# A change to a kernel

A Trainium2 kernel in Tile for eight cores. Each change is traced through the code before it is run; then its result is given, and at the end why.

## The inputs

From the reference program:

~~~python
kernel_name = 'mk_seq_preln_d1_jaxref_r4_335a24'
~~~

The reference program's inputs, by name, type and shape, before any split over the cores:

~~~text
L0_attn_x: bfloat16 [8, 1024, 256]
L0_attn_ln_g: bfloat16 [256]
L0_attn_ln_b: bfloat16 [256]
L0_attn_W_in: bfloat16 [1024, 256]
L0_attn_conv_w: bfloat16 [512, 4]
L0_attn_conv_b: bfloat16 [512]
L0_attn_W_xp: bfloat16 [48, 512]
L0_attn_W_dt: bfloat16 [512, 16]
L0_attn_b_dt: bfloat16 [512]
L0_attn_A_log: bfloat16 [512, 16]
L0_attn_D: bfloat16 [512]
L0_attn_W_out: bfloat16 [256, 512]
L0_ffn_router_w: bfloat16 [256, 8]
L0_ffn_router_b: bfloat16 [8]
L0_ffn_we_gate: bfloat16 [8, 256, 256]
L0_ffn_we_up: bfloat16 [8, 256, 256]
L0_ffn_we_down: bfloat16 [8, 256, 256]
~~~

## The kernel

This version passes the check below.

~~~python
from contextlib import ExitStack
from concourse import bass, masks, mybir
BF = mybir.dt.bfloat16
F32 = mybir.dt.float32
FH = mybir.dt.float16
U32 = mybir.dt.uint32
I32 = mybir.dt.int32
ALU = mybir.AluOpType
AF = mybir.ActivationFunctionType
ET = mybir.EngineType
EPS = 1e-5
CHUNKS = [(0, 256), (256, 512), (768, 256)]
NDA = 8
WARM = 7
LIMIT = {"S": 2.0, "G": 3.5, "T": 3.0}
RELEASE = "release"
class Meter:
    def __init__(self):
        self.t = {"V": 0.0, "S": 0.0, "G": 0.0, "T": 0.0}
        self.act = None
    def backlog(self, e):
        return self.t[e] - self.t["V"]
    def settle(self):
        for e in "SGT":
            self.t[e] = max(self.t[e], self.t["V"] - 0.3)
    def cost(self, e, op, args, kw):
        out = args[0] if args else kw["out"]
        shape = list(out.shape)
        n = 1
        for d in shape[1:]:
            n *= d
        if e == "S":
            c = 0.19 + n / 1200.0
            f = kw.get("func", args[2] if len(args) > 2 and op == "activation" else None)
            kind = {AF.Silu: "silu", AF.Softplus: "softplus", AF.Exp: "exp"}.get(f)
            if kind and kind != self.act:
                self.act = kind
                c += 1.28
            return c
        if e == "G":
            return 0.06 + n * 0.00198
        if e == "T":
            return 0.02 + n * 0.00055 * (4 if args[1].dtype == F32 else 1)
        if op == "tensor_tensor_scan":
            return 0.07 + n * 0.00209
        slow = any(getattr(a, "dtype", None) == F32 and len(getattr(a, "shape", ())) > 1 and a.shape[-1] > 1 for a in args)
        return 0.07 + n * (0.00104 if slow else 0.00052)
class Metered:
    def __init__(self, eng, key, meter):
        self.eng, self.key, self.meter = eng, key, meter
    def __getattr__(self, op):
        f = getattr(self.eng, op)
        if op in ("dma_start",) or not callable(f):
            return f
        def call(*args, **kw):
            self.meter.t[self.key] += self.meter.cost(self.key, op, args, kw)
            return f(*args, **kw)
        return call
def input_shard_spec():
    return {"L0_attn_x": (("core_a", "core_b", "hbm"), None, None)}
def kernel(tc, ins, outs):
    nc = tc.nc
    mt = Meter()
    V, S, G, T_ = (Metered(e, k, mt) for e, k in ((nc.vector, "V"), (nc.scalar, "S"), (nc.gpsimd, "G"), (nc.tensor, "T")))
    SY = nc.sync
    x_d = ins["L0_attn_x"]
    out = outs[0]
    NCH = len(CHUNKS)
    with ExitStack() as es:
        cst = es.enter_context(tc.sbuf_pool(name="cst", bufs=1))
        ch = es.enter_context(tc.sbuf_pool(name="ch", bufs=1))
        wk = es.enter_context(tc.sbuf_pool(name="wk", bufs=2))
        drp = es.enter_context(tc.tile_pool(name="drp", bufs=2, space=bass.MemoryType.DRAM))
        pb = es.enter_context(tc.psum_pool(name="pb", bufs=2))
        py = es.enter_context(tc.psum_pool(name="py", bufs=1))
        pf = es.enter_context(tc.psum_pool(name="pf", bufs=2))
        pk = es.enter_context(tc.psum_pool(name="pk", bufs=2))
        pa = es.enter_context(tc.psum_pool(name="pa", bufs=1))
        es.enter_context(tc.manual_schedule(engines={ET.Activation, ET.PE, ET.DVE, ET.Pool}))
        def ct(ci, shape, dt_, name, m=2):
            return ch.tile(shape, dt_, name=name, tag=f"{name}_{ci % m}", bufs=1)
        xt = cst.tile([128, 8, 256], BF, name="xt")
        xv = x_d[0, :, :].rearrange("(b p) d -> p b d", p=128)
        nb0 = CHUNKS[0][1] // 128
        SY.dma_start(out=xt[:, 0:nb0, :], in_=xv[:, 0:nb0, :])
        w_in = ch.tile([128, 8, 256], BF, name="w_in", tag="ev")
        wiv = ins["L0_attn_W_in"][:, :].rearrange("(a p) d -> p a d", p=128)
        cw = cst.tile([128, 4, 4], BF, name="cw")
        S.dma_start(out=cw[:], in_=ins["L0_attn_conv_w"][:, :].rearrange("(a p) k -> p a k", p=128))
        S.dma_start(out=w_in[:, 0:4, :], in_=wiv[:, 0:4, :])
        def colload(name, key, n):
            t = cst.tile([128, n], BF, name=name)
            SY.dma_start(out=t[:], in_=ins[key][:].rearrange("(a p) -> p a", p=128))
            return t
        lng_b = colload("lng_b", "L0_attn_ln_g", 2)
        lnb_b = colload("lnb_b", "L0_attn_ln_b", 2)
        cb_b = colload("cb_b", "L0_attn_conv_b", 4)
        S.dma_start(out=w_in[:, 4:8, :], in_=wiv[:, 4:8, :])
        wxp = cst.tile([48, 512], BF, name="wxp")
        SY.dma_start(out=wxp[:], in_=ins["L0_attn_W_xp"][:, :])
        wdt = cst.tile([128, 4, 16], BF, name="wdt")
        S.dma_start(out=wdt[:], in_=ins["L0_attn_W_dt"][:, :].rearrange("(a p) r -> p a r", p=128))
        alog = cst.tile([128, 4, 16], BF, name="alog")
        S.dma_start(out=alog[:], in_=ins["L0_attn_A_log"][:, :].rearrange("(a p) r -> p a r", p=128))
        bdt_b = colload("bdt_b", "L0_attn_b_dt", 4)
        Dp_b = colload("Dp_b", "L0_attn_D", 4)
        SY.dma_start(out=xt[:, nb0:8, :], in_=xv[:, nb0:8, :])
        w_out = ch.tile([128, 2, 512], BF, name="w_out", tag="x2n")
        SY.dma_start(out=w_out[:], in_=ins["L0_attn_W_out"][:, :].rearrange("(a p) e -> p a e", p=128))
        rw = cst.tile([128, 2, 8], BF, name="rw")
        SY.dma_start(out=rw[:], in_=ins["L0_ffn_router_w"][:, :].rearrange("(a p) e -> p a e", p=128))
        rb = cst.tile([128, 8], BF, name="rb")
        SY.dma_start(out=rb[:], in_=ins["L0_ffn_router_b"][:].unsqueeze(0).broadcast_to([128, 8]))
        wg = cst.tile([128, 8, 2, 256], BF, name="wg")
        wu = cst.tile([128, 8, 2, 256], BF, name="wu")
        wd = cst.tile([128, 8, 2, 256], BF, name="wd")
        idb = cst.tile([128, 128], BF, name="idb")
        masks.make_identity(nc, idb[:])
        mhalf = cst.tile([128, 8], F32, name="mhalf")
        V.memset(mhalf[:], -0.5)
        ebase = cst.tile([128, 64], F32, name="ebase")
        V.memset(ebase[:], 2.718281828459045)
        scr = cst.tile([128, 1], F32, name="scr")
        S.activation(scr[:], mhalf[:, 0:1], AF.Silu)
        stt = cst.tile([128, 8, 6], F32, name="stt")
        mvt = cst.tile([128, 8, 2], F32, name="mvt")
        smt = cst.tile([128, 7, 8], F32, name="smt")
        idh = cst.tile([128, 128], FH, name="idh")
        idf = cst.tile([128, 128], F32, name="idf")
        mk = cst.tile([128, 128, 2], FH, name="mk")
        sel = cst.tile([8, 8, 128], FH, name="sel")
        iota8 = cst.tile([128, 8], F32, name="iota8")
        rbf = cst.tile([128, 8], F32, name="rbf")
        rwf = cst.tile([128, 2, 8], F32, name="rwf")
        woT = cst.tile([128, 4, 256], BF, name="woT")
        wu4 = cst.tile([128, 2, 4, 4, 128], FH, name="wu4")
        wxT = cst.tile([128, 4, 48], BF, name="wxT")
        wdT = cst.tile([16, 512], BF, name="wdT")
        wzT = cst.tile([128, 2, 512], BF, name="wzT")
        dgD = cst.tile([128, 4, 128], BF, name="dgD")
        nA = cst.tile([128, 4, 16], F32, name="nA")
        cols = cst.tile([128, 16], F32, name="cols")
        lng, lnb, cb, bdt, Dp = cols[:, 0:2], cols[:, 2:4], cols[:, 4:8], cols[:, 8:12], cols[:, 12:16]
        cwf = cst.tile([128, 4, 4], F32, name="cwf")
        hst = cst.tile([128, 2, 4, 16], F32, name="hst")
        carry = set()
        wc = cst.tile([128, 2, 4, 16], F32, name="wc")
        wcb = cst.tile([128, 2, 4, 16], BF, name="wcb")
        def rsq(o, i, n):
            t = ch.tile([128, n], F32, name="rsqt", bufs=2)
            V.tensor_scalar(t[:], i, EPS, None, ALU.add)
            G.tensor_tensor(o, t[:], mhalf[:, 0:n], ALU.pow)
        def stats(bs, be):
            n = be - bs
            for b in range(bs, be):
                V.bn_stats(stt[:, b, :], xt[:, b, :])
            for b in range(bs, be):
                V.bn_aggr(mvt[:, b, :], stt[:, b, :])
            m, v = mvt[:, bs:be, 0], mvt[:, bs:be, 1]
            r1, q, g, sc, r1p, nmr, nms = (smt[:, i, bs:be] for i in range(7))
            rsq(r1, v, n)
            yield
            V.tensor_tensor(q, v, r1, ALU.mult)
            V.tensor_tensor(q, q, r1, ALU.mult)
            rsq(g, q, n)
            yield
            V.tensor_tensor(sc, r1, g, ALU.mult)
            V.tensor_scalar(r1p, r1, 1.0, None, ALU.add)
            V.scalar_tensor_tensor(nmr, m, -1.0, r1, ALU.mult, ALU.mult)
            V.scalar_tensor_tensor(nms, m, -1.0, sc, ALU.mult, ALU.mult)
        state = {}
        def vg():
            return G if mt.backlog("G") < 1.0 else V
        def evac():
            return S.copy if mt.backlog("S") < 0.4 else V.tensor_copy
        rr = [0]
        def pft(shape, dt_):
            return pf.tile(shape, dt_, name="pft")
        def pkt(shape, dt_):
            return pk.tile(shape, dt_, name="pkt")
        def any_t(shape, dt_):
            rr[0] += 1
            return (pft if rr[0] % 2 else pkt)(shape, dt_)
        def dgw_make(a, eng):
            t = wk.tile([128, 4, 128], BF, name="dgw", tag="hc", bufs=5)
            for k in range(4):
                if eng is S:
                    S.activation(t[:, k, :], idb[:], AF.Copy, scale=cwf[:, a, k : k + 1])
                else:
                    eng.tensor_scalar(t[:, k, :], idb[:], cwf[:, a, k : k + 1], None, ALU.mult)
            return t
        def wfold(a, dgw):
            for kd in range(2):
                p = any_t([128, 512], F32)
                T_.matmul(p[:], w_in[:, a, kd * 128 : (kd + 1) * 128], dgw[:], start=True, stop=True)
                dst = wu4[:, kd, a, :, :]
                if kd == 0:
                    S.copy(dst, p[:].rearrange("p (k e) -> p k e", k=4))
                else:
                    V.tensor_copy(dst, p[:].rearrange("p (k e) -> p k e", k=4))
        def prep_x():
            V.tensor_copy(cb, cb_b[:])
            p = any_t([128, 4, 48], BF)
            for a in range(4):
                T_.transpose(p[:, a, :], wxp[:, a * 128 : (a + 1) * 128], idb[0:48, 0:48])
            V.tensor_copy(wxT[:], p[:])
            p = any_t([16, 512], BF)
            for a in range(4):
                T_.transpose(p[:, a * 128 : (a + 1) * 128], wdt[:, a, :], idb[:])
            V.tensor_copy(wdT[:], p[:])
            V.tensor_copy(bdt, bdt_b[:])
        def prep_z():
            for kd in range(2):
                p = any_t([128, 512], BF)
                for a in range(4):
                    T_.transpose(p[:, a * 128 : (a + 1) * 128], w_in[:, 4 + a, kd * 128 : (kd + 1) * 128], idb[:])
                V.tensor_copy(wzT[:, kd, :], p[:])
        def prep_g():
            G.tensor_copy(mk[:], idb[:].unsqueeze(2).broadcast_to([128, 128, 2]))
            G.tensor_copy(nA[:], alog[:])
            G.tensor_tensor(nA[:].rearrange("p a n -> p (a n)"), ebase[:], nA[:].rearrange("p a n -> p (a n)"), ALU.pow)
            G.tensor_scalar(nA[:], nA[:], -1.0, None, ALU.mult)
            G.tensor_copy(Dp, Dp_b[:])
            for a in range(4):
                G.tensor_scalar(dgD[:, a, :], idb[:], Dp[:, a : a + 1], None, ALU.mult)
        def prep_late():
            for t, k in ((wg, "L0_ffn_we_gate"), (wu, "L0_ffn_we_up"), (wd, "L0_ffn_we_down")):
                SY.dma_start(out=t[:], in_=ins[k][:, :, :].rearrange("e (a p) f -> p e a f", p=128))
            yield
            for hh in range(2):
                p = pft([128, 4, 128], BF)
                for a in range(4):
                    T_.transpose(p[:, a, :], w_out[:, hh, a * 128 : (a + 1) * 128], idb[:])
                yield
                S.copy(woT[:, :, hh * 128 : (hh + 1) * 128], p[:])
                yield
            masks.make_identity(nc, idf[:])
            i8 = cst.tile([128, 8], I32, name="iota8i")
            G.iota(i8[:], pattern=[[1, 8]], base=0, channel_multiplier=0)
            yield
            V.tensor_copy(iota8[:], i8[:])
            V.tensor_copy(rbf[:], rb[:])
            V.tensor_copy(rwf[:], rw[:])
            V.tensor_copy(sel[:], idb[0:8, 0:8].unsqueeze(2).broadcast_to([8, 8, 128]))
            yield
        def front(ci, pro=False):
            t0, T = CHUNKS[ci]
            nb = T // 128
            b0 = t0 // 128
            ptile = any_t if pro else pft
            xh = ch.tile([128, nb, 256], FH, name="xh")
            res = ct(ci, [128, nb, 256], FH, "res", 3)
            xn = ct(ci, [128, 2, T + 3], FH, "xn")
            state[ci, "xn"], state[ci, "res"] = xn, res
            if ci == 0:
                V.memset(xn[:, :, 0:3], 0.0)
            else:
                po = state[ci - 1, "xn"]
                pT = CHUNKS[ci - 1][1]
                V.tensor_copy(xn[:, :, 0:3], po[:, :, pT : pT + 3])
            def affine(o, i, mul, add, V_args):
                if not pro and mt.backlog("S") < 0.5:
                    S.activation(o, i, AF.Identity, scale=mul, bias=add)
                else:
                    V.tensor_scalar(o, i, *V_args)
            for b in range(nb):
                k = b0 + b
                m_, s_, nm = mvt[:, k, 0:1], smt[:, 3, k : k + 1], smt[:, 6, k : k + 1]
                affine(xh[:, b, :], xt[:, k, :], s_, nm, (m_, s_, ALU.subtract, ALU.mult))
            yield
            ps = []
            for kd in range(2):
                p = ptile([128, T], FH)
                ps.append(p)
                for b in range(nb):
                    T_.transpose(p[:, b * 128 : (b + 1) * 128], xh[:, b, kd * 128 : (kd + 1) * 128], idh[:])
                if not pro:
                    yield
            for kd in range(2):
                S.activation(xn[:, kd, 3:], ps[kd][:], AF.Identity, scale=lng[:, kd : kd + 1], bias=lnb[:, kd : kd + 1])
            yield
            for b in range(nb):
                k = b0 + b
                r_, nm = smt[:, 4, k : k + 1], smt[:, 5, k : k + 1]
                affine(res[:, b, :], xt[:, k, :], r_, nm, (r_, nm, ALU.mult, ALU.add))
            uc = ct(ci, [128, 4, T], FH, "uc")
            sz = ct(ci, [128, 4, T], BF, "sz", 3)
            state[ci, "uc"], state[ci, "sz"] = uc, sz
            pend = {}
            def umm(a):
                p = pend[a] = ptile([128, T], F32)
                for i, (kd, k) in enumerate([(kd, k) for kd in range(2) for k in range(4)]):
                    T_.matmul(p[:], wu4[:, kd, a, k, :], xn[:, kd, k : k + T], start=i == 0, stop=i == 7)
            def zmm(a):
                p = pend[4 + a] = ptile([128, T], F32)
                for kd in range(2):
                    T_.matmul(p[:], wzT[:, kd, a * 128 : (a + 1) * 128], xn[:, kd, 3 : 3 + T], start=kd == 0, stop=kd == 1)
            Bt = ct(ci, [128, nb, 16], FH, "Bt")
            dh = ch.tile([16, T], BF, name="dh")
            dl = ch.tile([16, T], BF, name="dl")
            dt = ct(ci, [128, 4, T], F32, "dt")
            dtu = {}
            Bd = ct(ci, [128, nb, 8, 128, 2], FH, "Bd")
            dT = ct(ci, [128, 4, T], BF, "dT")
            Cb = ct(ci, [128, 16, T], FH, "Cb")
            state[ci, "Bd"], state[ci, "dT"], state[ci, "Cb"] = Bd, dT, Cb
            ev = V.tensor_copy if pro else (lambda o, i: evac()(o, i))
            def usilu(a):
                S.activation(uc[:, a, :], pend[a][:], AF.Silu, bias=cb[:, a : a + 1])
            def zsilu(a):
                S.activation(sz[:, a, :], pend[4 + a][:], AF.Silu)
            def xpB():
                p = pend["B"] = ptile([128, nb, 16], F32)
                for b in range(nb):
                    for a in range(4):
                        T_.matmul(p[:, b, :], uc[:, a, b * 128 : (b + 1) * 128], wxT[:, a, 16:32], start=a == 0, stop=a == 3)
            def xpd():
                p = pend["d"] = ptile([16, T], F32)
                for a in range(4):
                    T_.matmul(p[:], wxT[:, a, 0:16], uc[:, a, :], start=a == 0, stop=a == 3)
            def xpC():
                p = pend["C"] = ptile([16, T], F32)
                for a in range(4):
                    T_.matmul(p[:], wxT[:, a, 32:48], uc[:, a, :], start=a == 0, stop=a == 3)
            def dhl():
                ev(dh[:], pend["d"][:])
                V.tensor_tensor(dl[:], pend["d"][:], dh[:], ALU.subtract)
            def Cout():
                C = ch.tile([16, T], FH, name="C", tag="xh")
                ev(C[:], pend["C"][:])
                Cd = drp.tile([16, T], FH, name="Cd")
                SY.dma_start(out=Cd[:], in_=C[:])
                for g4 in range(4):
                    SY.dma_start(
                        out=Cb[:, 4 * g4 : 4 * g4 + 4, :],
                        in_=Cd[4 * g4 : 4 * g4 + 4, :].unsqueeze(0).broadcast_to([128, 4, T]),
                    )
            def dmm(a):
                p = pend["t", a] = ptile([128, T], F32)
                T_.matmul(p[:], wdT[:, a * 128 : (a + 1) * 128], dh[:], start=True, stop=False)
                T_.matmul(p[:], wdT[:, a * 128 : (a + 1) * 128], dl[:], start=False, stop=True)
            def splus(a):
                S.activation(dt[:, a, :], pend["t", a][:], AF.Softplus, bias=bdt[:, a : a + 1])
            def Bdiag(b, h, eng):
                eng.tensor_tensor(
                    Bd[:, b, 4 * h : 4 * h + 4],
                    mk[:].unsqueeze(1).broadcast_to([128, 4, 128, 2]),
                    Bt[:, b, 8 * h : 8 * h + 8].rearrange("p (g j) -> p g j", j=2).unsqueeze(2).broadcast_to([128, 4, 128, 2]),
                    ALU.mult,
                )
            def dtumul(a, eng):
                dtu[a] = ch.tile([128, T], BF, name="dtu", bufs=2)
                eng.tensor_tensor(dtu[a][:], dt[:, a, :], uc[:, a, :], ALU.mult)
                eng.memset(dt[:, a, 0:1], 1e30)
                state[ci, "dt"] = dt
                state[ci, "dta"] = a
            def wmul():
                G.tensor_tensor(wc[:, ci % 2], nA[:], dt[:, :, 0:1].broadcast_to([128, 4, 16]), ALU.mult)
            def wexp():
                S.activation(wc[:, ci % 2], wc[:, ci % 2], AF.Exp)
                state[ci, "w"] = 3
            def dtT(a):
                p = pend["T", a] = ptile([128, T], BF)
                for b in range(nb):
                    T_.transpose(p[:, b * 128 : (b + 1) * 128], dtu[a][:, b * 128 : (b + 1) * 128], idb[:])
            def dTev(a):
                S.copy(dT[:, a, :], pend["T", a][:])
                state[ci, "ready"] = a
            if pro:
                umm(0)
                umm(1)
                usilu(0)
                umm(2)
                usilu(1)
                umm(3)
                yield
                usilu(2)
                usilu(3)
                xpd()
                dhl()
                xpB()
                S.copy(Bt[:], pend["B"][:])
                zmm(0)
                zmm(1)
                zsilu(0)
                zsilu(1)
                zmm(2)
                zmm(3)
                zsilu(2)
                zsilu(3)
                for b in range(nb):
                    Bdiag(b, 0, V)
                dmm(0)
                dmm(1)
                splus(0)
                dmm(2)
                splus(1)
                dmm(3)
                splus(2)
                dtumul(0, V)
                splus(3)
                dtT(0)
                dtumul(1, V)
                xpC()
                dTev(0)
                yield
                Cout()
                for a in range(1, 4):
                    dtT(a)
                    if a == 1:
                        for b in range(nb):
                            Bdiag(b, 1, V)
                    if a < 3:
                        dtumul(a + 1, V)
                    yield
                    dTev(a)
                return
            umm(0)
            yield
            umm(1)
            yield
            yield "silu"
            for a in range(4):
                usilu(a)
                if a < 2:
                    umm(a + 2)
                else:
                    zmm(a - 2)
                yield
            zsilu(0)
            xpd()
            yield
            zsilu(1)
            zmm(2)
            yield
            dhl()
            zmm(3)
            yield
            zsilu(2)
            zsilu(3)
            yield RELEASE
            xpB()
            yield
            ev(Bt[:], pend["B"][:])
            xpC()
            yield
            Cout()
            yield
            for b in range(nb):
                for h in range(2):
                    Bdiag(b, h, vg())
                    yield
            dmm(0)
            dmm(1)
            yield
            yield "softplus"
            for a in range(4):
                splus(a)
                if a < 2:
                    dmm(a + 2)
                yield
            yield RELEASE
            wmul()
            dtumul(0, vg())
            yield
            dtumul(1, vg())
            yield
            yield "exp"
            wexp()
            yield RELEASE
            for a in range(4):
                dtT(a)
                yield
                dTev(a)
                if a < 2:
                    dtumul(a + 2, vg())
                yield
        def back(ci, o, U, tail=None, alt=False, pt=None):
            t0, T = CHUNKS[ci]
            res, yg = state[ci, "res"], state[ci, "sz"]
            nb = U // 128
            NE = 256 // U
            tg = {"xTf": "x2n"}
            if alt:
                tg = {"x2n": "dT_1", "xTf": "dT_1", "wb": "Bd_1", "sg": "Cb_1", "x2": "uc_1", "xTb": "xn_1"}
            def bt(shape, dt_, name, bufs=1):
                if name in tg:
                    return ch.tile(shape, dt_, name=name, tag=tg[name], bufs=1)
                if alt and name != "ob":
                    return ch.tile(shape, dt_, name=f"{name}_alt")
                return ch.tile(shape, dt_, name=name, bufs=bufs)
            x2 = bt([128, nb, 256], F32, "x2")
            st = bt([128, nb, 6], F32, "st2")
            mv = bt([128, nb, 2], F32, "mv2")
            r2 = bt([128, nb], F32, "r2")
            x2n = bt([128, nb, 256], F32, "x2n")
            ptile = pt or pkt
            p = ptile([128, nb, 256], F32)
            for b in range(nb):
                for a in range(4):
                    T_.matmul(p[:, b, :], yg[:, a, o + b * 128 : o + (b + 1) * 128], woT[:, a, :], start=a == 0, stop=False)
                T_.matmul(p[:, b, :], idh[:], res[:, o // 128 + b, :], start=False, stop=True)
            yield
            if tail is None:
                yield
                yield
                evac()(x2[:], p[:])
            else:
                V.tensor_copy(x2[:], p[:])
            for b in range(nb):
                V.bn_stats(st[:, b, :], x2[:, b, :])
            for b in range(nb):
                V.bn_aggr(mv[:, b, :], st[:, b, :])
            rsq(r2[:], mv[:, :, 1], nb)
            yield
            yield
            yield
            nm2 = bt([128, nb], F32, "nm2")
            on_act = tail is None and mt.backlog("S") < 0.5
            if on_act:
                V.scalar_tensor_tensor(nm2[:], mv[:, :, 0], -1.0, r2[:], ALU.mult, ALU.mult)
            for b in range(nb):
                if on_act:
                    S.activation(x2n[:, b, :], x2[:, b, :], AF.Identity, scale=r2[:, b : b + 1], bias=nm2[:, b : b + 1])
                else:
                    V.tensor_scalar(x2n[:, b, :], x2[:, b, :], mv[:, b, 0:1], r2[:, b : b + 1], ALU.subtract, ALU.mult)
            yield
            xTf = bt([128, 2, U], F32, "xTf")
            xTb = bt([128, 2, U], BF, "xTb")
            p = ptile([128, 2, U], F32)
            for kd in range(2):
                for b in range(nb):
                    T_.transpose(p[:, kd, b * 128 : (b + 1) * 128], x2n[:, b, kd * 128 : (kd + 1) * 128], idf[:])
            yield
            (evac() if tail is None else V.tensor_copy)(xTb[:], p[:])
            S.copy(xTf[:], p[:])
            yield
            sg = bt([128, 8, 2, U], BF, "sg")
            def gu(w, e0):
                p = ptile([128, NE, 2, U], F32)
                for e in range(NE):
                    for f in range(2):
                        for kd in range(2):
                            T_.matmul(p[:, e, f, :], w[:, e0 + e, kd, f * 128 : (f + 1) * 128], xTb[:, kd, :], start=kd == 0, stop=kd == 1)
                return p
            L = bt([128, nb, 8], F32, "L")
            m8 = bt([128, nb, 8], F32, "m8")
            i8 = bt([128, nb, 8], U32, "i8")
            i8f = bt([128, nb, 2], F32, "i8f")
            w12 = bt([128, nb, 3], F32, "w12")
            w8 = bt([128, 2, nb, 8], F32, "w8")
            wT = bt([8, U], FH, "wT")
            wb = bt([128, 8, U], FH, "wb")
            def router():
                p = ptile([128, nb, 8], F32)
                for b in range(nb):
                    for kd in range(2):
                        T_.matmul(p[:, b, :], xTf[:, kd, b * 128 : (b + 1) * 128], rwf[:, kd, :], start=kd == 0, stop=kd == 1)
                yield
                V.tensor_tensor(L[:], p[:], rbf[:].unsqueeze(1).broadcast_to([128, nb, 8]), ALU.add)
                for b in range(nb):
                    V.max(m8[:, b, :], L[:, b, :])
                V.tensor_tensor(w12[:, :, 2:3], m8[:, :, 1:2], m8[:, :, 0:1], ALU.subtract)
                G.tensor_tensor(w12[:, :, 2], ebase[:, 0:nb], w12[:, :, 2], ALU.pow)
                for b in range(nb):
                    V.max_index(i8[:, b, :], m8[:, b, :], L[:, b, :])
                V.tensor_copy(i8f[:], i8[:, :, 0:2])
                yield
                yield
                yield
                V.tensor_scalar(w12[:, :, 0:1], w12[:, :, 2:3], 1.0, None, ALU.add)
                V.reciprocal(w12[:, :, 0:1], w12[:, :, 0:1])
                V.tensor_tensor(w12[:, :, 1:2], w12[:, :, 2:3], w12[:, :, 0:1], ALU.mult)
                for b in range(nb):
                    for i in range(2):
                        WE.tensor_scalar(w8[:, i, b, :], iota8[:], i8f[:, b, i : i + 1], w12[:, b, i : i + 1], ALU.is_equal, ALU.mult)
                WE.tensor_tensor(w8[:, 0], w8[:, 0], w8[:, 1], ALU.add)
                yield
                p = ptile([8, U], F32)
                for b in range(nb):
                    T_.transpose(p[:, b * 128 : (b + 1) * 128], w8[:, 0, b, :], idf[:])
                yield
                (evac() if tail is None else V.tensor_copy)(wT[:], p[:])
                if tail is None:
                    wd_ = drp.tile([8, U], FH, name="wd_")
                    SY.dma_start(out=wd_[:], in_=wT[:])
                    SY.dma_start(out=wb[:], in_=wd_[:].unsqueeze(0).broadcast_to([128, 8, U]))
                    return
                yield
                for e0 in range(0, 8, 512 // U):
                    p = ptile([128, 512 // U, U], F32)
                    for j in range(512 // U):
                        T_.matmul(p[:, j, :], sel[:, e0 + j, :], wT[:], start=True, stop=True)
                    yield
                    V.tensor_copy(wb[:, e0 : e0 + 512 // U, :], p[:])
            nE = 8 // NE
            WE = G if tail is None else V
            rt = router()
            pg = [gu(wg, 0)]
            next(rt)
            yield
            next(rt)
            pg.append(gu(wg, NE))
            yield
            yield "silu"
            for i in range(nE):
                S.activation(sg[:, i * NE : (i + 1) * NE], pg[i][:], AF.Silu)
                if i + 2 < nE:
                    pg.append(gu(wg, (i + 2) * NE))
                if (tail is not None or i < 3) and next(rt, "end") == "end":
                    rt = iter(())
                yield
                if tail is None and i == nE // 2 - 1:
                    yield RELEASE
                    yield
                    yield "silu"
            yield RELEASE
            for _ in rt:
                yield
            while state.get("acc") and tail is None:
                yield
            state["acc"] = True
            acc = pa.tile([128, nb, 256], F32, name="acc") if tail != 1 else pb.tile([128, nb, 256], F32, name="bp")
            def sgw(i):
                e0 = i * NE
                (vg() if tail is None else V).tensor_tensor(
                    sg[:, e0 : e0 + NE], sg[:, e0 : e0 + NE], wb[:, e0 : e0 + NE, :].unsqueeze(2).broadcast_to([128, NE, 2, U]), ALU.mult
                )
            def down(e0, aw):
                for e in range(NE):
                    for b in range(nb):
                        for f in range(2):
                            T_.matmul(
                                acc[:, b, :],
                                aw[:, e, f, b * 128 : (b + 1) * 128],
                                wd[:, e0 + e, f, :],
                                start=e0 + e == 0 and b == 0 and f == 0,
                                stop=e0 + e == 7 and f == 1,
                                skip_group_check=True,
                            )
            if tail is None:
                for _ in range(4):
                    yield
                sgw(0)
                yield
                sgw(1)
                yield
                sgw(2)
            else:
                sgw(0)
                sgw(1)
                sgw(2)
            pu = [gu(wu, 0)]
            yield
            paw = None
            for i in range(nE):
                e0 = i * NE
                if i + 1 < nE:
                    pu.append(gu(wu, e0 + NE))
                aw = wk.tile([128, NE, 2, U], BF, name="aw", bufs=2)
                if tail is None and mt.backlog("S") < 0.5:
                    us = wk.tile([128, NE, 2, U], BF, name="us", bufs=1)
                    S.copy(us[:], pu[i][:])
                    V.tensor_tensor(aw[:], us[:], sg[:, e0 : e0 + NE], ALU.mult)
                else:
                    V.tensor_tensor(aw[:], pu[i][:], sg[:, e0 : e0 + NE], ALU.mult)
                if i + 3 < nE:
                    sgw(i + 3)
                if paw:
                    down(*paw)
                paw = (e0, aw)
                yield
            down(*paw)
            yield
            yield
            ob = bt([128, nb * 256], BF, "ob", 2)
            V.tensor_tensor(ob[:], acc[:].rearrange("p b d -> p (b d)"), x2[:].rearrange("p b d -> p (b d)"), ALU.add)
            state["acc"] = False
            if tail is None:
                send([(t0 + o, U, ob)])
            else:
                state["ob", tail] = (t0 + o, U, ob)
            yield
        def send(parts):
            evs = []
            for i, (t, U, ob) in enumerate(parts):
                evs.append(ch.tile([128, 8, U * 2], BF, name="ev", tag="Bd_0" if i else "ev"))
            with tc.collective(replica_groups=[list(range(8))], shared_outs=[e[:] for e in evs], sems=len(parts)) as cc:
                for e, sem, (t, U, ob) in zip(evs, cc.sems, parts):
                    cc.remote_dma_broadcast_einops(e[:], ob[:], remote_sem=sem, repeat="R p f -> S p R f")
                for e, sem in zip(evs, cc.sems):
                    cc.wait_inc(sem, 16, acquire=[e[:]])
            for e, (t, U, ob) in zip(evs, parts):
                for b in range(U // 128):
                    SY.dma_start(
                        out=out[:, t + b * 128 : t + (b + 1) * 128, :].rearrange("r p d -> p r d"),
                        in_=e[:, :, b * 256 : (b + 1) * 256],
                    )
        seq = [(ci, a, n) for ci in range(NCH) for a in range(4) for n in range(16)]
        NS = len(seq)
        dA_t, bp_t, hh_t, hc_t, y_t = {}, {}, {}, {}, {}
        done = {}
        emitted, bpe, ymp, yep = [0], [0], [0], [0]
        def exp_to(s):
            while emitted[0] <= min(s, NS - 1):
                e = emitted[0]
                ci, a, n = seq[e]
                if state.get((ci, "dta"), -1) < a:
                    return
                T = CHUNKS[ci][1]
                k = 512 // T
                if n % k == 0:
                    dA_t["cur"] = wk.tile([128, k, T], F32, name="dA", bufs=NDA)
                t = dA_t["cur"]
                S.activation(t[:, n % k, :], state[ci, "dt"][:, a, :], AF.Exp, scale=nA[:, a, n : n + 1])
                dA_t[e] = t
                done[e] = mt.t["S"]
                emitted[0] += 1
        def bp_to(s):
            while bpe[0] <= min(s, NS - 1):
                ci, a, n = seq[bpe[0]]
                if state.get((ci, "ready"), -1) < a:
                    return
                T = CHUNKS[ci][1]
                w = None
                if ci:
                    c2 = ci % 2
                    w = wcb[:, c2, a, :]
                    if (ci, a) not in carry:
                        G.tensor_tensor(w, wc[:, c2, a, :], hst[:, 1 - c2, a, :], ALU.mult)
                        carry.add((ci, a))
                k = 512 // T
                p = pb.tile([128, k, T], F32, name="bp")
                for b in range(T // 128):
                    T_.matmul(
                        p[:, :, b * 128 : (b + 1) * 128],
                        state[ci, "dT"][:, a, b * 128 : (b + 1) * 128],
                        state[ci, "Bd"][:, b, n // 2, :, n % 2 : n % 2 + k].rearrange("p t j -> p j t"),
                        start=True,
                        stop=w is None or b > 0,
                        skip_group_check=True,
                    )
                    if b == 0 and w is not None:
                        T_.matmul(p[:, :, 0], idb[:], w[:, n : n + k], start=False, stop=True, skip_group_check=True)
                bp_t[bpe[0]] = p
                done["b", bpe[0]] = mt.t["T"]
                bpe[0] += k
        def ymm(s):
            n = seq[s][2]
            if n == 3:
                while yep[0] < s - 3:
                    yev(yep[0])
                    yep[0] += 1
                for i in range(3):
                    ymm1(s - 3 + i)
            if n >= 3:
                ymm1(s)
        def ymm1(s):
            ci, a, n = seq[s]
            T = CHUNKS[ci][1]
            k, g = 512 // T, 1024 // T
            if n == 0:
                if a % k == 0:
                    y_t["cur"] = py.tile([128, k, T], F32, name="y")
                y_t[ci, a] = y_t["cur"][:, a % k, :]
                T_.matmul(y_t[ci, a], dgD[:, a, :], state[ci, "uc"][:, a, :], start=True, stop=False)
            T_.matmul(y_t[ci, a], idb[:], hc_t[ci, a, n // g][:, n % g, :], start=False, stop=n == 15)
        def yev(s):
            ci, a, n = seq[s]
            if n == 15:
                sz = state[ci, "sz"]
                V.tensor_tensor(sz[:, a, :], y_t[ci, a], sz[:, a, :], ALU.mult)
        def lag(ci):
            return 8 if CHUNKS[ci][1] == 256 else 6
        def scan_step(s):
            ci, a, n = seq[min(s, NS - 1)]
            T = CHUNKS[ci][1]
            k, g = 512 // T, 1024 // T
            if s < NS:
                exp_to(s + k - 1)
                bp_to(s - s % k + k)
            YD = lag(ci)
            while yep[0] <= min(s - YD - 3, NS - 1):
                yev(yep[0])
                yep[0] += 1
            while ymp[0] <= min(s - YD, NS - 1):
                ymm(ymp[0])
                ymp[0] += 1
            if s >= NS:
                return
            if n % g == 0:
                hh_t[0] = wk.tile([128, g, T], BF, name="hh", bufs=3)
            hh = hh_t[0]
            if n % k == 0:
                mt.t["V"] = max(mt.t["V"], done[s + k - 1] + 0.1, done["b", s] + 0.1)
                V.tensor_tensor_scan(
                    hh[:, n % g : n % g + k, :].rearrange("p k t -> p (k t)"),
                    dA_t[s][:].rearrange("p k t -> p (k t)"),
                    bp_t.pop(s)[:].rearrange("p k t -> p (k t)"),
                    0.0,
                    ALU.mult,
                    ALU.add,
                )
            dA_t.pop(s)
            if n % g == g - 1:
                q = n // g
                if ci + 1 < NCH:
                    G.tensor_copy(hst[:, ci % 2, a, g * q : g * q + g], hh[:, :, T - 1])
                hc = wk.tile([128, g, T], BF, name="hc", bufs=5)
                (V if s == NS - 1 or mt.backlog("G") > 2.2 else G).tensor_tensor(hc[:], hh[:], state[ci, "Cb"][:, g * q : g * q + g, :], ALU.mult)
                hc_t[ci, a, q] = hc
        class Stream:
            def __init__(self):
                self.q = []
                self.credit = 0.0
                self.kind = None
                self.want = None
                self.ok = lambda: True
            def busy(self):
                return bool(self.q)
            def step(self, other):
                if not self.q:
                    return False
                if self.want:
                    if other.kind not in (None, self.want) or not (other.kind or self.want == "exp" or self.ok()):
                        return False
                    self.kind, self.want = self.want, None
                    return self.step(other)
                while True:
                    r = next(self.q[0], "end")
                    if r == RELEASE:
                        self.kind = None
                    else:
                        break
                if r == "end":
                    self.q.pop(0)
                elif r is not None:
                    self.want = r
                    return self.step(other)
                return True
        F, B = Stream(), Stream()
        def units(ci):
            T = CHUNKS[ci][1]
            return [(ci, o, 256) for o in range(0, T, 256)]
        def prologue():
            nb0 = CHUNKS[0][1] // 128
            warm = pa.tile([128, 4, 128], F32, name="acc")
            for _ in range(9):
                T_.matmul(warm[:], idb[:], idb[:].unsqueeze(1).broadcast_to([128, 4, 128]), start=True, stop=True)
            st = stats(0, nb0)
            next(st)
            V.tensor_copy(idh[:], idb[:])
            V.tensor_copy(cwf[:], cw[:])
            next(st)
            d0 = dgw_make(0, V)
            d3 = dgw_make(3, S)
            d1 = dgw_make(1, V)
            wfold(0, d0)
            next(st, None)
            G.tensor_copy(lng, lng_b[:])
            G.tensor_copy(lnb, lnb_b[:])
            f = front(0, pro=True)
            next(f)
            d2 = dgw_make(2, V)
            wfold(1, d1)
            wfold(3, d3)
            next(f)
            wfold(2, d2)
            prep_g()
            prep_x()
            next(f)
            prep_z()
            next(f)
            F.q.append(f)
            F.q.append(stats(nb0, 8))
            F.q.append(prep_late())
        prologue()
        def room():
            return all(mt.backlog(e) < LIMIT[e] for e in LIMIT)
        s, ED = 0, 11
        late = None
        now = [0]
        def ok():
            k = 512 // CHUNKS[seq[now[0]][0]][1]
            return now[0] < 0 or emitted[0] >= min(NS, now[0] + k * 3) or seq[emitted[0]][0] != seq[now[0]][0]
        F.ok = B.ok = ok
        for e in "SGT":
            mt.t[e] = mt.t["V"]
        while s < NS + ED + 1:
            ci = seq[min(s, NS - 1)][0]
            if s < NS and s == ci * 64 and ci + 1 < NCH:
                F.q.append(front(ci + 1))
            if s < NS and ci >= 1 and s == ci * 64 + ED + 1:
                us = units(ci - 1)
                if ci == NCH - 1 and len(us) > 1:
                    F.q.append(back(*us[0], pt=pft))
                    late = back(*us[1], alt=True)
                else:
                    B.q.extend(back(*u) for u in us)
            if s < NS and late and s == ci * 64 + ED + 7:
                B.q.append(late)
                late = None
            if s < NS:
                nci, na, _ = seq[min(s + 4, NS - 1)]
                now[0] = -1 if state.get((nci, "ready"), -1) < na else s
                while state.get((nci, "ready"), -1) < na:
                    if not F.step(B):
                        B.step(F)
                if not (F.kind or B.kind):
                    k = 512 // CHUNKS[ci][1]
                    top = s + k * (NDA - 1) - 1
                    exp_to(min(s + 2 * k - 1, top))
                    while s % k == 0 and emitted[0] <= min(top, NS - 1) and mt.backlog("S") < 1.1:
                        e0 = emitted[0]
                        exp_to(e0)
                        if emitted[0] == e0:
                            break
            now[0] = s if s < NS else -1
            if s + 6 < NS:
                cj, aj, nj = seq[s + 6]
                if cj and nj == 0 and state.get((cj, "w"), -1) >= aj:
                    c2 = cj % 2
                    G.tensor_tensor(wcb[:, c2, aj, :], wc[:, c2, aj, :], hst[:, 1 - c2, aj, :], ALU.mult)
                    carry.add((cj, aj))
            scan_step(s)
            mt.settle()
            if F.busy() and (s < 6 or F.kind or room()):
                F.step(B)
            if B.busy() and (B.kind or room()):
                B.step(F)
            if s < NS and CHUNKS[ci][1] == 512:
                for x, y in ((F, B), (B, F)):
                    if x.kind:
                        x.step(y)
            s += 1
        now[0] = -1
        S.activation(scr[:], mhalf[:, 0:1], AF.Silu)
        while F.busy() or B.busy():
            F.step(B)
            B.step(F)
        F.q.append(back(NCH - 1, 0, 128, 0, pt=pft))
        B.q.append(back(NCH - 1, 128, 128, 1, alt=True))
        hot = pb.tile([128, 512], F32, name="bp")
        def warm(k):
            for _ in range(k):
                T_.matmul(hot[:], idb[:], wzT[:, 0, :], start=True, stop=True)
        it = 0
        while F.busy() or B.busy():
            for x, y in ((F, B), (B, F)):
                if x.busy():
                    x.step(y)
                if it < WARM:
                    warm(1)
            it += 1
        send([state["ob", 0], state["ob", 1]])
~~~

## The check

Each version is built for the chip and then run in the instruction-level simulator with its race detector on. The run must end, and the outputs must be finite and agree with the reference within bounds. A version can fail by a data race, a semaphore race, a deadlock, NaN or inf, wrong values, a read of memory that it has not written, or a refusal by the build. The simulator fills memory that was never written with NaN and refuses most reads of bytes that still belong to an earlier tile. Tile gives a tile its slot at its first write; tiles of one tag take their slots in the order in which the code first writes them, while other ready work may be reordered; a deadlock over slots is found when the kernel is built.

## Change 1, to the kernel above

~~~diff
--- before.py
+++ after.py
@@ -9,7 +9,7 @@
 AF = mybir.ActivationFunctionType
 ET = mybir.EngineType
 EPS = 1e-5
-CHUNKS = [(0, 256), (256, 512), (768, 256)]
+CHUNKS = [(0, 384), (384, 384), (768, 256)]
 NDA = 8
 WARM = 7
 LIMIT = {"S": 2.0, "G": 3.5, "T": 3.0}
@@ -841,7 +841,7 @@
         F, B = Stream(), Stream()
         def units(ci):
             T = CHUNKS[ci][1]
-            return [(ci, o, 256) for o in range(0, T, 256)]
+            return [(ci, o, min(256, T - o)) for o in range(0, T, 256)]
         def prologue():
             nb0 = CHUNKS[0][1] // 128
             warm = pa.tile([128, 4, 128], F32, name="acc")
@@ -928,7 +928,7 @@
                 F.step(B)
             if B.busy() and (B.kind or room()):
                 B.step(F)
-            if s < NS and CHUNKS[ci][1] == 512:
+            if s < NS and CHUNKS[ci][1] > 256:
                 for x, y in ((F, B), (B, F)):
                     if x.kind:
                         x.step(y)
~~~

### Trace

1. The diff, hunk by hunk.
 - `CHUNKS` goes from 256/512/256 to 384/384/256. This alters T, nb, `k = 512 // T` and `g = 1024 // T`, and with them tiles dA, bp, y, hh, hc, Bd, dT, Cb, uc, dt, xn, res and sz.
 - `units` now clips the last unit, so 384 yields (ci, 0, 256) and (ci, 256, 128). This touches `back` with U=128, and `send`.
 - The extra-step condition becomes `> 256`, so chunks 0 and 1 both step streams that hold a kind.

2. Space. Tags with m=2 held 256+512 columns and now hold 384+384. Tags with m=3 held 1024 in total and still do. Bd_0 grows 8192 to 12288 bytes and Bd_1 shrinks by the same. xh, dh, dl and dtu shrink. No growth.

3. Scan at T=384: k=1, g=2. dA is [128,1,384]; bp and y take 1536 bytes, inside one 2 KiB bank. `bp_to(s - s % k + k)` keeps bp s and s+1 live, two slots of `pb`. In bp the `start=True` at b=1 and b=2 clears bits of the bank but not data, as the Trainium skill's PSUM page states; the carry matmul at b=0 precedes them, so column 0 is already summed.

4. hc and y. Lag is 6. hc 0 is made at step 1 and read when n=3 is handled, at step 9; the hcs made at 1, 3, 5 and 7 are live then, and the fifth comes after. `y` has one buffer, and `yev` of the previous a runs before its n=0 matmul. The 384 to 256 change at s=128 raises lag to 8; `yev(127)` runs at s=138, before the s=140 `back`. Closed.

5. Prologue: nb0=3, stats(0,3) then stats(3,8); front(0) reads blocks 0..2 and front(1) blocks 3..5 after its stats. PSUM allocation counts do not depend on T. Closed.

6. `back` at U=128 with `tail=None`: NE=2, nE=4. `gu` fills 2·2·128·4 = 2048 bytes, one bank. Router advances at i=0,1,2; RELEASE comes at i=1; sgw(0..2) then sgw(3). aw is 1024 bytes as before. ev is [128,8,256], and out rows 256..383 are written. The shapes and indices agree.

7. Does the second chunk-0 unit collide with another `back`? At s=76 `B.q.extend(back(*u) for u in us)` queues back(0,0,256) and back(0,256,128), both `alt=False`. At s=140 `F.q.append(back(*us[0], pt=pft))` queues back(1,0,256), also `alt=False`. Its PSUM comes from pf, but x2, st2, mv2, x2n, sg and wb share one-buffer tags with B's units.

8. Count of B calls. U=256: 9 yields up to xTf, 2 at gu, 8 silu, 1 after the middle RELEASE, 1 for the router rest, 4+2 around sgw, 1 for pu, 8 in the loop, 2+1 at the end, plus the end call: 40. U=128 has 4+4 loop trips instead of 8+8: 32. Total 72. One call per s is made; the extra calls while B holds silu save about 4 and 2, leaving about 66 steps. From s=76 that ends at s=141 if no call is refused.

9. Refusals: `B.kind or room()` needs T, S and G backlogs under the limits while front(2) adds umm groups of 8 matmuls (about 1.85 each) against a scan step of 0.87; `want` also waits while F holds softplus or exp. Several refused calls are expected, so B's second unit is still open past s=143. The old code had one 40-call unit in this window.

10. F's fourth call, about s=143, writes `x2`. That slot is freed only after B's `V.tensor_tensor(ob[:], acc..., x2...)`, emitted later. If V writes x2, V waits on its own later instruction. If S copies it, the next `V.bn_stats` waits on S, again ahead of the ob add. With manual schedule on V and S, that is a cycle. `state["acc"]` guards only acc and comes after x2.

11. `late` has alt tags and is queued behind B's unit, so it adds nothing earlier.

12. Weighing: shapes, space and accumulation hold. The one-buffer x2 tag shared by two interleaved `back` generators depends on the meter, with a margin of about two steps at best. A slot deadlock at build is the forecast.

Verdict before the run: it deadlocks (chance of passing: 22 in 100).

### Result

The version deadlocked.

~~~text
concourse.bass_interp.DeadlockException: Deadlock detected!
Tile x2_2719 (needed by I-2773, InstTensorCopy from kernel.py::57) is waiting for a slot of tag 'x2' (without tag= or offset=, a tile's tag is its name) of pool 'ch' (bufs=1); all of that tag's slots are held by x2_2324.
Tile bp_2821 (needed by I-2822, InstMatmult from kernel.py::57) is waiting for a slot of tag 'bp' (without tag= or offset=, a tile's tag is its name) of pool 'pb' (bufs=2); all of that tag's slots are held by bp_2766, bp_2796.
If the tiles on a line above must be live at the same time, raise bufs= for their tag or give some of them another tag.
Core 0, ins I-2774, InstBNStats from kernel.py::57 deadlocked waiting for instruction I-2773, InstTensorCopy from kernel.py::57 to complete in instruction I-2774
Core 0, ins I-2775, InstBNStats from kernel.py::57 deadlocked waiting for instruction I-2773, InstTensorCopy from kernel.py::57 to complete in instruction I-2775
Core 0, ins I-2780, InstTensorTensor from kernels/tile_own_9436c41
~~~

## Why change 1 failed

Another version passed the same check. Against the failing version:

~~~diff
--- before.py
+++ after.py
@@ -893,8 +893,8 @@
             if s < NS and ci >= 1 and s == ci * 64 + ED + 1:
                 us = units(ci - 1)
                 if ci == NCH - 1 and len(us) > 1:
-                    F.q.append(back(*us[0], pt=pft))
-                    late = back(*us[1], alt=True)
+                    B.q.append(back(*us[0]))
+                    F.q.append(back(*us[1], alt=True, pt=pft))
                 else:
                     B.q.extend(back(*u) for u in us)
             if s < NS and late and s == ci * 64 + ED + 7:
~~~

With `CHUNKS` at 384, chunk 0 now yields two units. At s=76 `B.q.extend(back(*u) for u in us)` puts both in B. At s=140 `F.q.append(back(*us[0], pt=pft))` starts back(1, 0, 256) in F. None of the three is `alt`, so each takes its `x2` from the same one-buffer tag.

The message says x2_2719, first written by the TensorCopy I-2773, waits for the slot held by x2_2324. Two BNStats, I-2774 and I-2775, wait on I-2773. Two mean nb=2, hence F's 256-row unit. The holder is likely B's second unit, back(0, 256, 128). Its `x2` is last read by `V.tensor_tensor(ob[:], acc..., x2..., ALU.add)`, which the code emits later on V. V is in `manual_schedule`, so it keeps emission order: I-2773 waits for an instruction behind it. The wait on `bp` probably follows from V standing still.

The deciding rule is in the code and the message: one buffer per tag, and a fixed order per engine. The earlier kernel gave B a single unit of 40 calls from s=76, which left the slot free by then.

The repair's `B.q.append(back(*us[0]))` queues the unit behind chunk 0's units, and the unit sent to F is `alt=True`, with `x2` in tag uc_1. That is a cure.

On a chip. The build stops while the instructions are being ordered, so no program exists and nothing reaches a chip.

The trace in hindsight. The forecast was right, by the right cause. Step 10 decided it, resting on steps 7 to 9: two interleaved `back` generators on one `x2` slot, and V waiting for its own later add.

Recounted: 40 + 32 = 72 calls, less 4 and 2 extra silu calls, leaves 66, ending at s=141 if none is refused. F's fourth call falls at s=143 at the earliest.

Step 9 is false in "umm groups of 8 matmuls (about 1.85 each)": front(2) has T=256, so a group costs 8 × (0.02 + 256 × 0.00055) = 1.29; 1.85 belongs to T=384. Its refused calls were an estimate, not counted. The result settles that the units overlapped; the message names no engine, and step 10 closes the cycle either way.

To carry over. When a change of chunk sizes gives one stream a second unit, recount its calls against the step at which another stream starts a generator with the same one-buffer tags. If the two can overlap on an engine whose order is fixed, check that the holder's last read is emitted before the newcomer's first write.
